# A change to a kernel

A Trainium2 kernel in raw Bass. Each change is traced through the code before it is run; then its result is given, and at the end why.

## The inputs

The reference program's inputs, by name, type and shape:

~~~text
L0_attn_x: float32 [2, 1024, 128]
L0_attn_q_w: float32 [128, 128]
L0_attn_q_b: float32 [128]
L0_attn_k_w: float32 [128, 128]
L0_attn_k_b: float32 [128]
L0_attn_v_w: float32 [128, 128]
L0_attn_v_b: float32 [128]
L0_attn_out_w: float32 [128, 128]
L0_attn_out_b: float32 [128]
L0_attn_proj: float32 [32, 8]
L0_attn_gamma: float32 [128]
L0_attn_beta: float32 [128]
L0_ffn_norm_w: float32 [128]
L0_ffn_wq: float32 [128, 2048]
L0_ffn_keys: float32 [8, 32, 2, 128]
L0_ffn_expert_down: float32 [1024, 128]
L0_ffn_expert_up: float32 [1024, 128]
L1_attn_Wq: float32 [128, 128]
L1_attn_Wk: float32 [128, 128]
L1_attn_Wv: float32 [128, 128]
L1_attn_Wo: float32 [128, 128]
L1_ffn_gate_w: float32 [15, 128]
L1_ffn_fc1_w: float32 [15, 256, 128]
L1_ffn_fc1_b: float32 [15, 256]
L1_ffn_geglu_mult: float32 [15, 128]
L1_ffn_fc2_w: float32 [15, 128, 128]
L1_ffn_fc2_b: float32 [15, 128]
L1_ffn_s_fc1_w: float32 [512, 128]
L1_ffn_s_fc1_b: float32 [512]
L1_ffn_s_geglu_mult: float32 [256]
L1_ffn_s_fc2_w: float32 [128, 256]
L1_ffn_s_fc2_b: float32 [128]
L2_attn_Wq: float32 [2, 128, 128]
L2_attn_Wk: float32 [128, 128]
L2_attn_Wv: float32 [128, 128]
L2_attn_Wo: float32 [128, 256]
L2_ffn_router_weight: float32 [32, 128]
L2_ffn_e_score_bias: float32 [32]
L2_ffn_gate_up_proj: float32 [32, 128, 128]
L2_ffn_down_proj: float32 [32, 128, 64]
L2_ffn_shared_gate_w: float32 [128, 128]
L2_ffn_shared_up_w: float32 [128, 128]
L2_ffn_shared_down_w: float32 [128, 128]
L3_attn_Wq: float32 [128, 1024]
L3_attn_Wk: float32 [128, 1024]
L3_attn_Wv: float32 [128, 1024]
L3_attn_Wg: float32 [128, 1024]
L3_attn_Wa: float32 [128, 16]
L3_attn_ba: float32 [16]
L3_attn_Wo: float32 [1024, 128]
L3_attn_gn_w: float32 [1024]
L3_attn_gn_b: float32 [1024]
L3_ffn_w_gate: float32 [352, 128]
L3_ffn_w_up: float32 [352, 128]
L3_ffn_w_down: float32 [128, 352]
~~~

## The kernel

This version passes the check below. Parts that the changes do not touch are left out, as marked.

~~~python
from contextlib import ExitStack
from itertools import zip_longest
import numpy as np
import concourse.bass as bass
from concourse import mybir
FP32 = mybir.dt.float32
FP32R = mybir.dt.float32r
BF16 = mybir.dt.bfloat16
I32 = mybir.dt.int32
ALU = mybir.AluOpType
ACT = mybir.ActivationFunctionType
AX = mybir.AxisListType
P = 128
B = 2
T = 1024
NT = B * T // P
CT = T // P
GT = 4
NG = NT // GT
# ... lines 20 to 31 left out
    fv_proj fv_squared fv_maps fv_features fv_v fv_v_out fv_scores fv_masked fv_sums fv_sums_out fv_k_tok
    fv_k_tok_out fv_state fv_state_new fv_sums_tok fv_attn fv_attn_t fv_attn_t_out fv_out fv_res fv_val fv_var
    fv_std fv_rstd fv_final fv_biased
""", """
    po_tile po_qkv po_qkv_out po_attn po_attn_t po_attn_t_out po_out po_added
""", """
# ... lines 38 to 44 stand in the diff
    dg_cols dg_rows dg_rows_act dg_rows_dve dg_v dg_v_act dg_v_dve dg_rest
    dh_w_high dh_w_low dh_proj dh_half dh_qk dh_query_decay dh_scaled dh_k_tok dh_k_tok_out dh_decayed_v dh_scores
    dh_exponents dh_exp dh_weighted dh_state dh_states dh_o dh_o_out
    do_loaded do_wg_high do_wg_low do_moments do_means do_var do_std do_gates_ps do_gates do_gated do_out do_added
""")
COUNTERS = """
# ... lines 51 to 55 left out
    xn_ready_act xn_ready xn_transposed
# ... lines 57 to 61 left out
        self.sem = sem
        self.base = 1
    def at(self, n):
        return self.base + n
    def passed(self, n):
        self.base += n
class Core:
    def __init__(self, nc, ctx):
        self.nc, self.ctx = nc, ctx
# ... lines 71 to 79 left out
        self.xn = self.keep("x_norm", [P, NT, P])
        self.xnT = self.keep("x_norm_t", [P, NT * P])
        self.stats = self.keep("norm_stats", [P, NT, 6])
        self.mv = self.keep("norm_mv", [P, NT, 2])
        self.measured = False
        self.ident = self.keep("ident", [P, P])
        self.causal = self.keep("causal", [P, P])
        self.ones = self.keep("ones", [P, P])
        self.ones_row = self.ones[0:1, :]
        self.comb_dram = nc.dram_tensor("comb_dram", (PART, B * T), FP32, kind="Internal").ap()
        self.banks = ctx.enter_context(nc.psum_tensor("bank", [P, 8, 512], FP32))
        self.bank = [self.banks[:, i, :] for i in range(8)]
    def keep(self, name, shape, dt=FP32):
        return self.ctx.enter_context(self.nc.sbuf_tensor(name, shape, dt))
    def scratch(self, ctx, name, shape, dt=FP32):
# ... lines 95 to 98 left out
def constants(k, x_dram, load=None):
# ... lines 100 to 102 left out
    with nc.Block() as block:
# ... lines 104 to 120 left out
        def _(pool):
            nc.gpsimd.memset(k.ones[:], 1.0)
            nc.gpsimd.drain()
            nc.gpsimd.affine_select(k.ident[:], k.ones[:], pattern=[[1, P]], base=0, channel_multiplier=-1,
                                    compare_op=ALU.is_equal, fill=0.0)
            nc.gpsimd.affine_select(k.causal[:], k.ones[:], pattern=[[1, P]], base=0, channel_multiplier=-1,
                                    compare_op=ALU.is_ge, fill=0.0)
    x_in.passed(16)
def measure(k, tiles):
    nc = k.nc
    for t in tiles:
        nc.vector.bn_stats(k.stats[:, t, :], k.x[:, t, :])
    nc.vector.drain()
    for t in tiles:
        nc.vector.bn_aggr(k.mv[:, t, :], k.stats[:, t, :])
    nc.vector.drain()
class Norm:
    ACT_TILE = GT - 1
    def __init__(self, k, ctx, rms_eps=None):
        s = lambda name: k.scratch(ctx, "norm_" + name, [P, NT])
        self.k, self.rms_eps, self.measured = k, rms_eps, k.measured
        k.measured = False
        self.var, self.std, self.rstd, self.shift = s("var"), s("std"), s("rstd"), s("shift")
        self.roots = 1 if rms_eps is None else 2
# ... lines 145 to 151 stand in the diff
            measure(k, range(NT))
        nc.vector.tensor_scalar_add(var[:], mv[:, :, 1], LN_EPS).then_inc(self.var_ready.sem, 1)
        dve.wait_ge(self.std_ready.sem, self.std_ready.at(1))
        nc.vector.reciprocal(rstd[:], std[:])
        nc.vector.drain()
        if self.rms_eps is not None:
            nc.vector.tensor_tensor(var[:], mv[:, :, 1], rstd[:], ALU.mult)
            nc.vector.drain()
            nc.vector.tensor_tensor(var[:], var[:], rstd[:], ALU.mult)
            nc.vector.drain()
            nc.vector.tensor_scalar_add(var[:], var[:], self.rms_eps).then_inc(self.var_ready.sem, 1)
            dve.wait_ge(self.std_ready.sem, self.std_ready.at(2))
            nc.vector.reciprocal(std[:], std[:])
            nc.vector.drain()
            nc.vector.tensor_tensor(rstd[:], rstd[:], std[:], ALU.mult)
# ... lines 167 to 172 stand in the diff
            nc.vector.tensor_scalar(k.xn[:, t, :], k.x[:, t, :], mv[:, t, 0:1], rstd[:, t:t + 1],
                                    ALU.subtract, ALU.mult).then_inc(self.xn_ready.sem, 1)
    def tensor(self, pe, groups=range(NG)):
        k, nc = self.k, self.k.nc
        for g in groups:
            for j in range(GT):
                t = g * GT + j
                if j == self.ACT_TILE:
                    pe.wait_ge(self.xn_ready_act.sem, self.xn_ready_act.at(g + 1))
                else:
# ... lines 183 to 194 stand in the diff
    def copy_turned(self, act, g):
# ... lines 196 to 207 stand in the diff
    nc = k.nc
    with ExitStack() as ctx:
        n = Norm(k, ctx, rms_eps)
        block = ctx.enter_context(nc.Block())
        @block.sync
        def _(sp):
            if load is not None:
                load(sp)
        @block.vector
        def _(dve):
            n.vector(dve)
        @block.tensor
        def _(pe):
            if turn:
                n.tensor(pe)
        @block.scalar
        def _(act):
            n.scales(act)
            for g in range(NG if turn else 0):
                n.copy_turned(act, g)
    n.passed(turn)
PK_H, PK_K, PK_TOP = 8, 32, 16
PK_E = PK_K * PK_K
RMS_EPS = 1e-5
# ... lines 232 to 239 left out
PK_UNDER = 1.0 - 2.0 ** -21
PK_PAIRS = PK_H // 2
class ProductKeys:
    def __init__(self, k, ctx, x_dram, wqT, keysT, downT, up, norm_w):
# ... lines 244 to 246 left out
        self.up = k.scratch(ctx, "pk_up", [P, PK_E // P, P])
# ... lines 248 to 250 left out
        with ExitStack() as inner:
# ... lines 252 to 254 left out
            def load(sp):
# ... lines 256 to 259 left out
                sp.dma_start(self.up[:], up.rearrange("(c p) d -> p c d", p=P)).then_inc(loaded.sem, 16)
# ... lines 261 to 266 left out
            def _(pool):
                pool.wait_ge(n_.affine.sem, n_.affine.at(1))
# ... lines 269 to 290 left out
def product_key_ffn(k, pk, load=None):
# ... lines 292 to 298 left out
     least_ready, added, below, last_paired, last_added, last_weighted) = [k.counter(n) for n in names]
# ... lines 300 to 303 left out
    with ExitStack() as ctx:
        scaled_before = pk.normed is not None
        n_ = pk.normed if scaled_before else Norm(k, ctx, RMS_EPS)
# ... lines 307 to 331 left out
        def _(pool):
            def split_low(i):
                pool.wait_ge(sim_high.sem, sim_high.at(i + 1))
                nc.gpsimd.tensor_tensor(parts2[:, i % 2, :, 1, :], sims2[:, i % 2].rearrange("p h a k -> p h (a k)"),
                                        parts2[:, i % 2, :, 0, :].bitcast(FP32), ALU.subtract).then_inc(sim_low.sem, 1)
# ... lines 337 to 345 left out
            def add_candidates(i):
                sims, best, cand = sims2[:, i % 2], best2[:, i % 2], cand2[:, i % 2]
                pool.wait_ge(best_ready.sem, best_ready.at(i + 1))
                nc.gpsimd.tensor_tensor(not_best2[:, i % 2], sims[:, :, 1, :], best[:, :, 1, 0:1].to_broadcast([P, PK_H, PK_K]),
                                        ALU.subtract).then_inc(below.sem, 1)
# ... lines 351 to 374 left out
            def add(i):
                pool.wait_ge(product_out.sem, product_out.at(i + 1))
                nc.gpsimd.tensor_tensor(k.x[:, i, :], k.x[:, i, :], halved[:, i % 2, :], ALU.add).then_inc(added.sem, 1)
# ... lines 378 to 398 left out
        def _(pe):
            def project(i):
                if i <= 1:
                    pe.wait_ge(n_.copied.sem, n_.copied.at(NG if i else 1))
                if i == 1:
                    pe.wait_ge(sim_t_out.sem, sim_t_out.at(2))
                elif i == 2:
                    pe.wait_ge(sim_high.sem, sim_high.at(2))
                elif i > 2:
                    pe.wait_ge(gelu.sem, gelu.at(2 * (i - 2)))
                nc.tensor.matmul(high_ps, k.xnT[:, i * P:(i + 1) * P], pk.simw[:], start=True, stop=True).then_inc(sim.sem, 1)
            def turn(i, e):
# ... lines 411 to 424 left out
            def hide(i, e):
                if e == 1:
                    pe.wait_ge(gelu.sem, gelu.at(2 * i + 1))
                elif i < NT - 1:
                    pe.wait_ge(sim_t_out.sem, sim_t_out.at(2 * i + 4))
                else:
                    pe.wait_ge(gelu.sem, gelu.at(2 * i))
                for c in range(NCH // 2):
                    at = e * HALF + c * P
                    ins = nc.tensor.matmul(high_ps[:, c * P:(c + 1) * P], pk.down[:, at:at + P],
                                           k.xnT[:, i * P:(i + 1) * P], start=True, stop=True)
                ins.then_inc(hidden.sem, 1)
# ... lines 437 to 522 left out
        def _(act):
            def read_sims(i):
                act.wait_ge(sim.sem, sim.at(i + 1))
                nc.scalar.copy(sims2[:, i % 2].rearrange("p h a k -> p (h a k)"), high_ps).then_inc(sim_out.sem, 1)
                nc.scalar.copy(parts2[:, i % 2, :, 0, :],
                               high_ps.rearrange("p (h n) -> p h n", h=PK_H)).then_inc(sim_high.sem, 1)
            def read_turned(i, e):
                act.wait_ge(sim_t.sem, sim_t.at(2 * i + e + 1))
                nc.scalar.copy(both[:, i % 2, heads_of(e), :].rearrange("p h n -> p (h n)"),
                               (low_ps, high_ps)[e]).then_inc(sim_t_out.sem, 1)
            def read_hidden(i, e):
                act.wait_ge(hidden.sem, hidden.at(2 * i + e + 1))
# ... lines 535 to 548 left out
            def read_least(i, e):
                act.wait_ge(rest_found.sem, rest_found.at(2 * i + e + 1))
                nc.scalar.activation(least2[:, i % 2, heads_of(e)], top[:, heads_of(e), PK_TOP - 1], ACT.Relu,
                                     scale=PK_UNDER).then_inc(least_ready.sem, 1)
# ... lines 553 to 734 left out
    def __init__(self, k, ctx, m, raw, units_dram, gate_dram, key_bias_dram=None, down_bias_dram=None):
        s = lambda name, shape: k.scratch(ctx, m.tag + "_" + name, shape)
        self.m, self.raw = m, raw
        self.gate = s("gate", [P, m.experts])
# ... lines 739 to 760 left out
        for sig in self.units_in:
# ... lines 762 to 771 left out
def experts_ffn(k, ew, load_next=None):
# ... lines 773 to 776 left out
    raw, gate, key_bias, down_bias = inp.raw, inp.gate, inp.key_bias, inp.down_bias
    E, C, U = m.experts, m.columns, m.units
# ... lines 779 to 785 left out
     rounded, hidden, down, down_out, turned, added, stored) = [k.counter(n) for n in names]
# ... lines 787 to 799 left out
    with ExitStack() as ctx:
        s = lambda name, shape, dt=FP32: k.scratch(ctx, "unit_" + name, shape, dt)
        var, std, rstd, shift = s("var", [P, NT]), s("std", [P, NT]), s("rstd", [P, NT]), s("shift", [P, NT])
# ... lines 803 to 811 left out
        unused = s("unused", [P, 2])
# ... lines 813 to 819 left out
        over = lambda a, n: a.unsqueeze(2).to_broadcast([P, n, E])
# ... lines 821 to 864 left out
        def _(pe):
            def turn_x(g):
                for j in range(GT):
                    t = g * GT + j
                    if j == ACT_TILE:
                        pe.wait_ge(xn_ready_act.sem, xn_ready_act.at(g + 1))
                    else:
                        pe.wait_ge(xn_ready.sem, xn_ready.at(g * (GT - 1) + j + 1))
                    ins = nc.tensor.transpose(norm_ps[g][:, j * P:(j + 1) * P], k.xn[:, t, :], k.ident[:])
                ins.then_inc(transposed.sem, 1)
# ... lines 875 to 895 left out
            def project(to, col, i):
                g, u = divmod(i, U)
                tokens = group_of(g)
                w_hi, w_lo = high[:, u, col:col + P], low[:, u, col:col + P]
                nc.tensor.matmul(to, w_hi, x_high[:, tokens], start=True, stop=False)
                nc.tensor.matmul(to, w_hi, x_low[:, tokens], start=False, stop=False)
                return nc.tensor.matmul(to, w_lo, x_high[:, tokens], start=False, stop=True)
# ... lines 903 to 963 left out
        def _(act):
            def normalise(t):
                nc.scalar.activation(k.xn[:, t, :], k.x[:, t, :], ACT.Identity, bias=shift[:, t:t + 1],
                                     scale=rstd[:, t:t + 1]).then_inc(xn_ready_act.sem, 1)
# ... lines 968 to 975 left out
            def exponentiate(half, tiles):
                ts = slice(tiles[0], tiles[-1] + 1)
# ... lines 978 to 991 left out
            def round_hidden(i):
                act.wait_ge(weighted.sem, weighted.at(i + 1))
                if i >= HB:
                    act.wait_ge(down.sem, down.at(i - HB + 1))
                nc.scalar.copy(hid_high[:, i % HB, :], hid[:, i % HB, :]).then_inc(rounded.sem, 1)
# ... lines 997 to 1041 left out
        def _(dve):
# ... lines 1043 to 1051 left out
            def shift_logits(half, tiles):
                ts, n = slice(tiles[0], tiles[-1] + 1), len(tiles)
# ... lines 1054 to 1058 left out
            def scale_probabilities(half, tiles):
                ts, n = slice(tiles[0], tiles[-1] + 1), len(tiles)
# ... lines 1061 to 1077 left out
            def choose(tiles):
                ts, n = slice(tiles[0], tiles[-1] + 1), len(tiles)
                nc.vector.tensor_tensor(key[:, ts, :], ranked[:, ts, :], over(top[:, ts, m.top - 1], n), ALU.is_ge)
                nc.vector.drain()
            def keep(tiles):
                ts = slice(tiles[0], tiles[-1] + 1)
                nc.vector.tensor_tensor(lg[:, ts, :], ex[:, ts, :], key[:, ts, :], ALU.mult)
                nc.vector.drain()
            def total(tiles):
                ts = slice(tiles[0], tiles[-1] + 1)
# ... lines 1088 to 1096 left out
            def weigh(g):
                ts = slice(g * GT, (g + 1) * GT)
# ... lines 1099 to 1112 left out
            def hide(i):
                nc.vector.drain()
                slot = i % COMB_SLOTS
                dve.wait_ge(comb_in[slot].sem, comb_in[slot].at(landed * (i // COMB_SLOTS + 1)))
                if i >= HB:
                    dve.wait_ge(hidden.sem, hidden.at(i - HB + 1))
                if m.biased:
                    ins = nc.vector.scalar_tensor_tensor(hid[:, i % HB, :], product_of(i), small[:, i % U, 2:3],
                                                         comb[:, slot, :], op0=ALU.mult, op1=ALU.mult)
                else:
                    ins = nc.vector.tensor_tensor(hid[:, i % HB, :], product_of(i), comb[:, slot, :], ALU.mult)
                ins.then_inc(weighted.sem, 1)
            def add(g):
                dve.wait_ge(turned.sem, turned.at(g + 1))
                xg = k.x[:, g * GT:(g + 1) * GT, :].rearrange("p t d -> p (t d)")
                nc.vector.tensor_tensor(xg, xg, out_ps[g % 2], ALU.add).then_inc(added.sem, 1)
                nc.vector.drain()
                measure(k, range(g * GT, (g + 1) * GT))
# ... lines 1131 to 1180 left out
    for sig in (var_ready, std_ready, affine, cleared):
        sig.passed(1)
    for sig in (logits, shifted, exped):
        sig.passed(2)
    for sig in (xn_ready_act, transposed, copied, x_rounded, x_low_ready, comb_ready, comb_t, comb_out, down_out, turned,
                added):
        sig.passed(NG)
    stored.passed(16 * NG)
    for slot, sig in enumerate(comb_in):
# ... lines 1190 to 1194 left out
    for sig in (gate_done, up_done, gated, product, weighted, rounded, hidden, down):
# ... lines 1196 to 1202 left out
def favor_attention(k, a):
# ... lines 1204 to 1211 left out
    H, D, M, G, V, NGR = FV_H, FV_D, FV_M, FV_G, FV_V, FV_GR
    SLOTS = 3
    with ExitStack() as ctx:
        n_ = Norm(k, ctx)
# ... lines 1216 to 1228 left out
        stats, mv = s("stats", [P, NT, 6]), s("mv", [P, NT, 2])
        var, std, rstd = s("var", [P, NT]), s("std", [P, NT]), s("rstd", [P, NT])
# ... lines 1231 to 1234 left out
        bank = k.bank
# ... lines 1236 to 1243 left out
        ENDS = (4, 8, 12, 14, 16)
        BEGINS = (0,) + ENDS[:-1]
# ... lines 1246 to 1253 left out
        def _(pool):
# ... lines 1255 to 1260 left out
            def finish(i):
                tiles = slice(BEGINS[i], ENDS[i])
                shape = [P, ENDS[i] - BEGINS[i], P]
                xs = k.xn[:, tiles, :]
                pool.wait_ge(rstd_ready.sem, rstd_ready.at(i + 1))
                nc.gpsimd.tensor_tensor(xs, xs, mv[:, tiles, 0:1].to_broadcast(shape), ALU.subtract)
                nc.gpsimd.drain()
                nc.gpsimd.tensor_tensor(xs, xs, gamma[:].unsqueeze(1).to_broadcast(shape), ALU.mult)
                nc.gpsimd.drain()
                nc.gpsimd.tensor_tensor(xs, xs, rstd[:, tiles].unsqueeze(2).to_broadcast(shape), ALU.mult)
                nc.gpsimd.drain()
                nc.gpsimd.tensor_tensor(k.x[:, tiles, :], k.x[:, tiles, :], xs, ALU.add).then_inc(final.sem, 1)
# ... lines 1273 to 1294 left out
        def _(pe):
            def project(i, g):
                pe.wait_ge(n_.copied.sem, n_.copied.at(max(g, i) + 1))
                if g >= 1:
                    pe.wait_ge(squared.sem, squared.at(2 * g + i - 1))
                nc.tensor.matmul(proj_ps[i][:], qkw[:, i, :], k.xnT[:, group(g)], start=True, stop=True).then_inc(proj.sem, 1)
# ... lines 1301 to 1414 left out
        def _(act):
            def exponentiate(i, g):
                act.wait_ge(maps.sem, maps.at(2 * g + i + 1))
                for j in range(0, NGR, 2):
                    ins = nc.scalar.activation(feats[:, i, j:j + 2, group(g)], k.banks[:, 4 + j:6 + j, :], ACT.Exp,
                                               bias=log_scale[:, 0:1], scale=float(D) ** -0.5)
# ... lines 1421 to 1556 left out
    for sig in (var_ready, std_ready, rstd_ready):
        sig.passed(len(ENDS))
    final.passed(POOLED)
    for sig in (v_ps, v_out):
        sig.passed(NG)
    for sig in (proj, squared, maps, features):
        sig.passed(2 * NG)
    for sig in (scores, masked, sums, sums_out, sums_tok, attn, attn_t, attn_t_out, out, res, val_set):
        sig.passed(NT)
    for sig in (k_tok, k_tok_out, state_ps, state_new):
# ... lines 1567 to 1569 left out
def position_attention(k, a):
    nc = k.nc
    names = ("loaded", "po_tile", "po_qkv", "po_qkv_out", "po_attn", "po_attn_t", "po_attn_t_out", "po_out", "po_added")
    loaded, tile_in, qkv, qkv_out, attn, attn_t, attn_t_out, out, added = [k.counter(n) for n in names]
    H, D = PO_H, PO_D
    with ExitStack() as ctx:
# ... lines 1576 to 1578 left out
        xt = s("xt", [P, 2, B, P])
# ... lines 1580 to 1587 left out
        norm(k, load=load)
        block = ctx.enter_context(nc.Block())
        bank = k.bank
# ... lines 1591 to 1601 left out
        def _(pe):
            def project(c, odd):
                pe.wait_ge(tile_in.sem, tile_in.at(c + 1))
                if not isinstance(c, int) or c >= 2:
                    pe.wait_ge(qkv_out.sem, qkv_out.at(c - 1))
                for b in range(B):
                    ins = nc.tensor.matmul(qkv_ps[odd][b][:, 0:3 * P], xt[:, odd, b, :], w[:], start=True, stop=True)
                ins.then_inc(qkv.sem, 1)
# ... lines 1610 to 1629 left out
        def _(act):
# ... lines 1631 to 1638 left out
            def read_turned(c):
                act.wait_ge(attn_t.sem, attn_t.at(c + 1))
                nc.scalar.copy(at_T[:].rearrange("p b d -> p (b d)"), turn_ps[:, 0:B * P]).then_inc(attn_t_out.sem, 1)
# ... lines 1642 to 1650 left out
        def _(dve):
# ... lines 1652 to 1678 left out
            def add(c):
                dve.wait_ge(out.sem, out.at(c + 1))
                for b in range(B):
                    t = b * CT + c
                    ins = nc.vector.tensor_tensor(k.x[:, t, :], k.x[:, t, :], out_ps[:, b * P:(b + 1) * P], ALU.add)
                ins.then_inc(added.sem, 1)
                nc.vector.drain()
# ... lines 1686 to 1695 left out
    for sig in (tile_in, qkv, qkv_out, attn, attn_t, attn_t_out, out, added):
# ... lines 1697 to 1699 left out
def rope_attention(k, a):
# ... lines 1701 to 1705 left out
     out_t, out_t_out, out, added) = [k.counter(n) for n in names]
    H, R = RO_H, RO_H + 1
    SCALE = float(P) ** -0.5
    with ExitStack() as ctx:
# ... lines 1710 to 1724 left out
        norm(k, load=load)
        block = ctx.enter_context(nc.Block())
        bank = k.bank
# ... lines 1728 to 1731 left out
        def _(pool):
# ... lines 1733 to 1737 left out
            with pool.Fori(0, B) as b:
                pool.wait_ge(v_ps.sem, v_ps.at(b))
                nc.gpsimd.tensor_copy(xb[:], k.xnT[:, bass.ts(b, T)]).then_inc(x_in.sem, 1)
        @block.tensor
        def _(pe):
            pe.wait_ge(loaded.sem, loaded.at(80))
            pe.wait_ge(set_up.sem, set_up.at(1))
            with pe.Fori(0, B) as b:
                pe.wait_ge(added.sem, added.at(CT * b))
# ... lines 1747 to 1777 left out
                def turn(u):
# ... lines 1779 to 1800 left out
                def turn_out(qt):
                    pe.wait_ge(normed.sem, normed.at(U * b + H * (qt + 1)))
                    pe.wait_ge(added.sem, added.at(CT * b + qt))
# ... lines 1804 to 1824 left out
        def _(act):
            with act.Fori(0, B) as b:
# ... lines 1827 to 1848 left out
                for u in range(U + 4):
                    if u >= 3 and (u - 3) % H == H - 1:
                        act.wait_ge(out_t.sem, out_t.at(CT * b + (u - 3) // H + 1))
                        nc.scalar.copy(o_T[:], bank[7][:, 0:H * P]).then_inc(out_t_out.sem, 1)
# ... lines 1853 to 1857 left out
        def _(dve):
            dve.wait_ge(loaded.sem, loaded.at(80))
            with dve.Fori(0, B) as b:
                n = 0
                for half in range(2):
                    cols = slice(half * 512, (half + 1) * 512)
# ... lines 1864 to 1906 left out
                def add(qt):
                    dve.wait_ge(out.sem, out.at(CT * b + qt + 1))
                    t = b * CT + qt
                    nc.vector.tensor_tensor(k.x[:, t, :], k.x[:, t, :], bank[7][:, 2 * P:3 * P], ALU.add).then_inc(added.sem, 1)
# ... lines 1911 to 1922 left out
    for sig in (x_in, v_ps, v_out):
        sig.passed(B)
    for sig in (proj, turned):
        sig.passed(B * 2 * R)
    for sig in (scores, maxed, exped, probs_t, low_out, summed, normed):
        sig.passed(B * U)
    high_out.passed(B * HIGH)
    for sig in (out_t, out_t_out, out, added):
        sig.passed(B * CT)
F4_I = 352
F4_BLOCK = 16
# ... lines 1934 to 1938 left out
F4_CHUNKS = [(0, P), (P, P), (2 * P, F4_I - 2 * P)]
class Fp4Scratch:
    def __init__(self, k, ctx, n):
        s = lambda name, m, dt=FP32: k.scratch(ctx, "f4_" + name, [P, m], dt)
        self.scale, self.inv = s("scale", n // F4_BLOCK), s("inv", n // F4_BLOCK)
        self.near, self.step, self.n = s("near", n), s("step", n, I32), n
def blocked(t):
    return t.rearrange("p (b e) -> p b e", e=F4_BLOCK)
def over(scale):
    return scale.unsqueeze(2).to_broadcast([P, scale.shape[1], F4_BLOCK])
def fp4_round_up(nc, f, x):
    scale, inv, near, step = f.scale[:], f.inv[:], f.near[:], f.step[:]
    nc.vector.tensor_reduce(scale, blocked(x), axis=AX.X, op=ALU.max, apply_absolute_value=True)
    nc.vector.drain()
    nc.vector.tensor_scalar(scale, scale, 1.0 / F4_MAX, F4_SCALE_MIN, ALU.mult, ALU.max)
    nc.vector.drain()
    nc.vector.reciprocal(inv, scale)
    nc.vector.drain()
    nc.vector.tensor_scalar_mul(inv, inv, F4_TIES_DOWN)
    nc.vector.drain()
    nc.vector.tensor_tensor(blocked(near), blocked(x), over(inv), ALU.mult)
    nc.vector.drain()
    nc.vector.tensor_scalar(step, near.bitcast(I32), F4_EXPONENT, None, ALU.bitwise_and)
    nc.vector.drain()
    nc.vector.tensor_scalar(step.bitcast(FP32), step.bitcast(FP32), 1.0, F4_ROUND, ALU.max, ALU.mult)
    nc.vector.drain()
    return nc.vector.tensor_tensor(near, near, step.bitcast(FP32), ALU.add)
# ... lines 1966 to 1971 left out
class Fp4Weights:
    def __init__(self, k, ctx, a):
        nc = k.nc
        self.up = k.scratch(ctx, "f4_up", [P, 2, F4_I])
        self.down = k.scratch(ctx, "f4_down", [P, 3, P])
        self.rows = k.scratch(ctx, "f4_rows", [P, 2, 3, P])
        self.cols = k.scratch(ctx, "f4_cols", [P, F4_I])
        self.k, self.dram, self.loaded = k, a, k.counter("f4_loaded")
    def load(self, sp):
        for i, name in enumerate(("f4_gate", "f4_upw")):
            for c, (at, n) in enumerate(F4_CHUNKS):
                sp.dma_start(self.rows[0:n, i, c, :], self.dram[name][at:at + n, :]).then_inc(self.loaded.sem, 16)
        sp.dma_start(self.cols[:], self.dram["f4_downw"]).then_inc(self.loaded.sem, 16)
    def quantise(self):
        k, rows, cols, loaded = self.k, self.rows, self.cols, self.loaded
        nc = k.nc
        rounded, turned = k.counter("f4_rounded"), k.counter("f4_turned")
        with ExitStack() as inner:
            f_rows, f_cols = Fp4Scratch(k, inner, 6 * P), Fp4Scratch(k, inner, F4_I)
            block = inner.enter_context(nc.Block())
            @block.gpsimd
            def _(pool):
                nc.gpsimd.memset(rows[F4_CHUNKS[2][1]:P, :, 2, :], 0.0).then_inc(loaded.sem, 16)
            @block.vector
            def _(dve):
                dve.wait_ge(loaded.sem, loaded.at(16 * 8))
                flat = rows[:].rearrange("p i c d -> p (i c d)")
                fp4(nc, f_rows, flat, flat).then_inc(rounded.sem, 1)
                fp4(nc, f_cols, cols[:], cols[:]).then_inc(rounded.sem, 1)
            @block.tensor
            def _(pe):
                pe.wait_ge(rounded.sem, rounded.at(2))
                for i in range(2):
                    for c, (at, n) in enumerate(F4_CHUNKS):
                        nc.tensor.transpose(k.bank[i][:, at:at + n], rows[0:n, i, c, :], k.ident[0:n, 0:n])
                for c, (at, n) in enumerate(F4_CHUNKS):
                    ins = nc.tensor.transpose(k.bank[2][0:n, c * P:(c + 1) * P], cols[:, at:at + n], k.ident[:])
                ins.then_inc(turned.sem, 1)
            @block.scalar
            def _(act):
                act.wait_ge(turned.sem, turned.at(1))
                for i in range(2):
                    nc.scalar.copy(self.up[:, i, :], k.bank[i][:, 0:F4_I])
                for c, (at, n) in enumerate(F4_CHUNKS):
                    nc.scalar.copy(self.down[0:n, c, :], k.bank[2][0:n, c * P:(c + 1) * P])
        loaded.passed(16 * 8)
        rounded.passed(2)
# ... lines 2019 to 2169 stand in the diff
def decay_attention(k, a):
    with ExitStack() as outer:
        keep = lambda name, shape, dt=FP32: k.scratch(outer, "de_" + name, shape, dt)
        values = keep("values", [P, DE_PAIRS, NT * P])
        stats = keep("stats", [P, DE_PAIRS * NG, 6])
# ... lines 2175 to 2178 left out
    nc.tensor.matmul(to, w_high, x_high, start=True, stop=False)
    nc.tensor.matmul(to, w_high, x_low, start=False, stop=False)
    return nc.tensor.matmul(to, w_low, x_high, start=False, stop=True)
def decay_heads(k, a, x_parts, values, stats):
    nc = k.nc
    D, NP, H = DE_D, DE_PAIRS, DE_H
# ... lines 2185 to 2197 left out
    (out_loaded, wg_high_ready, wg_low_ready, moments, means, var_ready, std_ready, gates_ps, gates, gated, out,
     added) = [k.counter(n) for n in names]
    GROUPS = (0, 2, 1, 3)
    CUM_HIGH, CUM_LOW, DEC_HIGH, DEC_LOW = [slice(i * H, (i + 1) * H) for i in range(4)]
    with ExitStack() as ctx:
        n_ = Norm(k, ctx)
# ... lines 2204 to 2210 left out
        cols = s("cols", [P, NT, P])
# ... lines 2212 to 2223 left out
        G = NP * B
        mv, mom = s("mv", [P, G, 2]), s("mom", [P, 2, G])
        avg, var, std = s("avg", [P, 2, G]), s("var", [P, G]), s("std", [P, G])
        scale, shift = s("scale", [P, NP, B]), s("shift", [P, NP, B])
# ... lines 2228 to 2230 left out
        sg = k.xnT[:].rearrange("p (m n) -> p m n", m=4)
# ... lines 2232 to 2235 left out
        bank = k.bank
# ... lines 2237 to 2239 left out
        flat = lambda t: t[:].rearrange("p t h -> p (t h)")
# ... lines 2241 to 2255 left out
        def _(pool):
# ... lines 2257 to 2263 left out
            nc.gpsimd.tensor_tensor(wv_low[:], wv[:], wv_high[:].bitcast(FP32), ALU.subtract).then_inc(wv_low_ready.sem, 1)
# ... lines 2265 to 2267 left out
            def split_weights(p):
                pool.wait_ge(w_high_ready.sem, w_high_ready.at(p + 1))
                nc.gpsimd.tensor_tensor(w_low[:, p % 2, :], w[:, p, :], w_high[:, p % 2, :].bitcast(FP32),
                                        ALU.subtract).then_inc(w_low_ready.sem, 1)
# ... lines 2272 to 2289 left out
            nc.gpsimd.tensor_tensor(wv_low[:], wg, wv_high[:].bitcast(FP32), ALU.subtract).then_inc(wg_low_ready.sem, 1)
        @block.tensor
        def _(pe):
            def make_logits(g):
                pe.wait_ge(n_.copied.sem, n_.copied.at(g + 1))
# ... lines 2295 to 2299 left out
            def sum_logs():
                pe.wait_ge(alpha_ready.sem, alpha_ready.at(1))
                nc.tensor.matmul(gate_bank[:, 0:NT * H], k.causal[:], la[:], start=True, stop=True)
                nc.tensor.matmul(gate_bank[:, NT * H:2 * NT * H], k.ones[:], la[:], start=True, stop=True).then_inc(cum.sem, 1)
# ... lines 2304 to 2406 left out
            def project_out(m):
                g, i = divmod(m, NP)
                pe.wait_ge(gated.sem, gated.at(m + 1))
                if i == 0 and g >= 2:
                    pe.wait_ge(added.sem, added.at(g - 1))
# ... lines 2412 to 2457 left out
            pe.wait_ge(moments.sem, moments.at(1))
# ... lines 2459 to 2465 left out
        def _(act):
# ... lines 2467 to 2471 left out
            def round_weights(p):
                if p >= 2:
                    act.wait_ge(proj.sem, proj.at(2 * NG * (p - 1)))
                nc.scalar.copy(w_high[:, p % 2, :], w[:, p, :]).then_inc(w_high_ready.sem, 1)
            def tanh_half(n):
                for i, ps in enumerate((query_ps, key_ps)):
                    act.wait_ge(proj.sem, proj.at(2 * n + i + 1))
                    nc.scalar.activation(th[:, i, :], ps[:], ACT.Tanh, scale=0.5).then_inc(half.sem, 1)
            def read_keys(n):
# ... lines 2481 to 2483 left out
                nc.scalar.copy(ktok[:], key_ps[:]).then_inc(k_tok_out.sem, 1)
            def decay_scores(n):
                p, q, g = place(n)
                for h in range(2):
# ... lines 2488 to 2490 left out
                    for j in range(GT):
                        t = g * GT + j
                        ins = nc.scalar.activation(ex[:, n % 2, h, j * P:(j + 1) * P], exp_ps[h][:, j * P:(j + 1) * P], ACT.Exp,
                                                   bias=ncum[:, t, 2 * p + h:2 * p + h + 1])
                    ins.then_inc(exped.sem, 1)
            def read_attention(n):
                p, q, g = place(n)
                act.wait_ge(o_ps_ready.sem, o_ps_ready.at(n + 1))
                nc.scalar.copy(values[:, p, g * 512:(g + 1) * 512], o_ps[:]).then_inc(o_out.sem, 1)
            def open_gates(m):
                act.wait_ge(gates_ps.sem, gates_ps.at(m + 1))
                if m >= AHEAD:
                    act.wait_ge(gated.sem, gated.at(m - AHEAD + 1))
                nc.scalar.activation(sg[:, m % AHEAD, :], gates_banks[m % AHEAD][:], ACT.Tanh, scale=0.5).then_inc(gates.sem, 1)
# ... lines 2505 to 2564 left out
        def _(dve):
# ... lines 2566 to 2643 left out
            def add(g):
                dve.wait_ge(out.sem, out.at(NP * (g + 1)))
                xs = k.x[:, g * GT:(g + 1) * GT, :].rearrange("p t d -> p (t d)")
                nc.vector.tensor_tensor(xs, xs, out_banks[g % 2][:], ALU.add).then_inc(added.sem, 1)
                nc.vector.drain()
                measure(k, range(g * GT, (g + 1) * GT))
# ... lines 2650 to 2719 left out
    for sig in (wg_high_ready, wg_low_ready, moments, means, var_ready, std_ready):
        sig.passed(1)
    added.passed(NG)
    for sig in (gates_ps, gates, gated, out):
        sig.passed(NG * NP)
    for sig in (x_high, x_low, rows_ps):
        sig.passed(NG)
    for sig in (wv_high_ready, wv_low_ready, logits, absolute, soft, alpha_ready, cum, cols_ready, rest_ready):
        sig.passed(1)
    for sig in (decays, rows_act, rows_dve):
# ... lines 2730 to 2733 left out
    for sig in (v_act, v_dve):
        sig.passed(NT)
    for sig in (w_high_ready, w_low_ready):
        sig.passed(NP)
    for sig in (query_decay, scaled, k_tok, k_tok_out, v_decayed, scores, state_ps, states, o_ps_ready, o_out):
        sig.passed(NU)
    for sig in (proj, half, qk_ready, exponents, exped, weighted):
        sig.passed(2 * NU)
def program(nc, a, out):
    with ExitStack() as ctx:
        k = Core(nc, ctx)
        f4 = Fp4Weights(k, ctx, a)
# ... lines 2746 to 2777 left out
def lay_out(inputs):
# ... lines 2779 to 2790 left out
    mult = np.concatenate([f["L1_ffn_geglu_mult"], f["L1_ffn_s_geglu_mult"].reshape(2, P)])
# ... lines 2792 to 2798 left out
    gate = np.concatenate([gu[:, :, 0].reshape(16, P, P), f["L2_ffn_shared_gate_w"][None]])
    up = np.concatenate([gu[:, :, 1].reshape(16, P, P), f["L2_ffn_shared_up_w"][None]])
# ... lines 2801 to 2848 left out
~~~

## The check

Each version is built for the chip and then run in the instruction-level simulator with its race detector on. The run must end, and the outputs must be finite and agree with the reference within bounds. A version can fail by a data race, a semaphore race, a deadlock, NaN or inf, wrong values, a read of memory that it has not written, or a refusal by the build. The simulator fills memory that was never written with NaN and refuses most reads of bytes that still belong to an earlier tile. The race detector takes semaphore waits and drains, with what follows from them, as order. Queue order serves between TensorE's matmuls and transposes, except in the row-tile case below; on another engine it does not order a compute instruction's write after an earlier compute instruction's read, whatever the distance. It also counts as data races, when nothing orders them, two engines on one PSUM bank and 32-partition quadrant, reads included; two matmuls from different row tiles of one tiling mode into one bank and quadrant; and two Pool instructions in which different Q7 cores both read or both write the same 16 partitions, the cores being counted from each operand's start partition. A wait on an engine's compute instruction covers its earlier compute instructions. Most reads of SBUF or PSUM bytes last written under another tensor's name are refused, padding included.

## Change 1, to the kernel above

~~~diff
--- before.py
+++ after.py
@@ -38,7 +38,7 @@
     ro_x_in ro_proj ro_turned ro_v ro_v_out ro_scores ro_max ro_exp ro_probs_t ro_probs_t_low ro_probs_t_high
     ro_sum ro_norm ro_out_t ro_out_t_copied ro_out ro_added
 """, """
-    f4_x_rounded f4_x_t f4_x_copied f4_tiles f4_products f4_gated f4_h f4_h_up f4_h_rounded f4_h_t f4_h_t_out
+    f4_x_rounded f4_x_t f4_x_copied f4_x_up f4_products f4_gated f4_h f4_h_up f4_h_rounded f4_h_t f4_h_t_out
     f4_out f4_added
 """, """
     dg_x_high dg_x_low dg_wv_high dg_wv_low dg_set dg_logits dg_abs dg_soft dg_alpha dg_cum dg_diff dg_decays
@@ -145,7 +145,7 @@
         self.var_ready, self.std_ready, self.affine = [k.counter("norm_" + n) for n in ("var_ready", "std_ready", "affine")]
         self.xn_ready_act, self.xn_ready = k.counter("xn_ready_act"), k.counter("xn_ready")
         self.transposed, self.copied = k.counter("xn_transposed"), k.counter("xnT_copied")
-    def vector(self, dve):
+    def moments(self, dve):
         k, nc, mv = self.k, self.k.nc, self.k.mv
         var, std, rstd, shift = self.var, self.std, self.rstd, self.shift
         if not self.measured:
@@ -167,6 +167,9 @@
             nc.vector.drain()
         nc.vector.scalar_tensor_tensor(shift[:], mv[:, :, 0], -1.0, rstd[:], op0=ALU.mult,
                                        op1=ALU.mult).then_inc(self.affine.sem, 1)
+    def vector(self, dve):
+        k, nc, mv, rstd = self.k, self.k.nc, self.k.mv, self.rstd
+        self.moments(dve)
         for t in range(NT):
             if t % GT == self.ACT_TILE:
                 continue
@@ -183,12 +186,15 @@
                     pe.wait_ge(self.xn_ready.sem, self.xn_ready.at(g * (GT - 1) + j + 1))
                 ins = nc.tensor.transpose(k.bank[g][:, j * P:(j + 1) * P], k.xn[:, t, :], k.ident[:])
             ins.then_inc(self.transposed.sem, 1)
-    def scales(self, act):
-        k, nc = self.k, self.k.nc
+    def roots_of(self, act):
+        nc = self.k.nc
         for r in range(self.roots):
             act.wait_ge(self.var_ready.sem, self.var_ready.at(r + 1))
             nc.scalar.activation(self.std[:], self.var[:], ACT.Sqrt).then_inc(self.std_ready.sem, 1)
         act.wait_ge(self.affine.sem, self.affine.at(1))
+    def scales(self, act):
+        k, nc = self.k, self.k.nc
+        self.roots_of(act)
         for t in range(self.ACT_TILE, NT, GT):
             nc.scalar.activation(k.xn[:, t, :], k.x[:, t, :], ACT.Identity, bias=self.shift[:, t:t + 1],
                                  scale=self.rstd[:, t:t + 1]).then_inc(self.xn_ready_act.sem, 1)
@@ -196,12 +202,12 @@
         k = self.k
         act.wait_ge(self.transposed.sem, self.transposed.at(g + 1))
         k.nc.scalar.copy(k.xnT[:, g * 512:(g + 1) * 512], k.bank[g][:]).then_inc(self.copied.sem, 1)
-    def passed(self, turn=True):
+    def passed(self, turn=True, act=NG, dve=NT - NG):
         self.var_ready.passed(self.roots)
         self.std_ready.passed(self.roots)
         self.affine.passed(1)
-        self.xn_ready.passed(NT - NG)
-        self.xn_ready_act.passed(NG)
+        self.xn_ready.passed(dve)
+        self.xn_ready_act.passed(act)
         self.transposed.passed(NG * turn)
         self.copied.passed(NG * turn)
 def norm(k, rms_eps=None, load=None, turn=True):
@@ -2019,151 +2025,187 @@
         turned.passed(1)
 def fp4_ffn(k, f4):
     nc = k.nc
-    norm(k, turn=False)
-    names = ("f4_x_rounded", "f4_x_t", "f4_x_copied", "f4_tiles", "f4_products", "f4_gated", "f4_h", "f4_h_up", "f4_h_rounded",
-             "f4_h_t", "f4_h_t_out", "f4_out", "f4_added")
-    (x_rounded, x_t, x_copied, tiles, products, gated, hidden, h_up, h_rounded, h_t, h_t_out, out, added) = [
+    names = ("f4_x_up", "f4_x_rounded", "f4_x_t", "f4_x_copied", "f4_products", "f4_gated", "f4_h", "f4_h_up",
+             "f4_h_rounded", "f4_h_t", "f4_h_t_out", "f4_out", "f4_added")
+    (x_up, x_rounded, x_t, x_copied, products, gated, hidden, h_up, h_rounded, h_t, h_t_out, out, added) = [
         k.counter(n) for n in names]
     S = 2
     NS = NT // S
     W = S * F4_I
+    GW = GT * P
+    ON_DVE = GT - 1
     with ExitStack() as ctx:
         s = lambda name, shape: k.scratch(ctx, "f4_" + name, shape)
-        f_x = Fp4Scratch(k, ctx, NT * P)
+        n_ = Norm(k, ctx)
+        f_x = [Fp4Scratch(k, ctx, GW) for _ in range(2)]
         f_h = [Fp4Scratch(k, ctx, W) for _ in range(2)]
-        xt = s("xt", [P, S * P])
-        sg, h, hq = s("sg", [P, S, F4_I]), s("h", [P, S, F4_I]), s("hq", [P, S, F4_I])
+        sg, h, hq = s("sg", [P, S, F4_I]), s("h", [P, S, F4_I]), s("hq", [P, 2, S, F4_I])
         hT = s("ht", [P, S, 3, P])
+        unused = s("unused", [P, 1])
         block = ctx.enter_context(nc.Block())
         bank = k.bank
+        x_of = lambda g: k.xn[:, g * GT:(g + 1) * GT, :].rearrange("p t d -> p (t d)")
+        hq_of = lambda i: hq[:, i % 2].rearrange("p s d -> p (s d)")
         @block.gpsimd
         def _(pool):
-            def take(i):
-                pool.wait_ge(products.sem, products.at(i))
-                nc.gpsimd.tensor_copy(xt[:], k.xnT[:, bass.ts(i, S * P)]).then_inc(tiles.sem, 1)
-            def round_off(i, odd):
-                f = f_h[odd]
+            def round_x(g):
+                f = f_x[g % 2]
+                pool.wait_ge(x_up.sem, x_up.at(g + 1))
+                nc.gpsimd.tensor_tensor(f.near[:], f.near[:], f.step[:].bitcast(FP32), ALU.subtract)
+                nc.gpsimd.drain()
+                nc.gpsimd.tensor_tensor(blocked(x_of(g)), blocked(f.near[:]), over(f.scale[:]),
+                                        ALU.mult).then_inc(x_rounded.sem, 1)
+            def round_hidden(i):
+                f = f_h[i % 2]
                 pool.wait_ge(h_up.sem, h_up.at(i + 1))
                 nc.gpsimd.tensor_tensor(f.near[:], f.near[:], f.step[:].bitcast(FP32), ALU.subtract)
                 nc.gpsimd.drain()
-                pool.wait_ge(h_t.sem, h_t.at(i))
-                nc.gpsimd.tensor_tensor(blocked(hq[:].rearrange("p s d -> p (s d)")), blocked(f.near[:]), over(f.scale[:]),
+                if i >= 2:
+                    pool.wait_ge(h_t.sem, h_t.at(i - 1))
+                nc.gpsimd.tensor_tensor(blocked(hq_of(i)), blocked(f.near[:]), over(f.scale[:]),
                                         ALU.mult).then_inc(h_rounded.sem, 1)
-            pool.wait_ge(x_copied.sem, x_copied.at(NG))
-            take(0)
-            take(1)
-            take(2)
-            round_off(0, 0)
-            with pool.Fori(1, NS // 2 - 1) as j:
-                take(2 * j + 1)
-                round_off(2 * j - 1, 1)
-                take(2 * j + 2)
-                round_off(2 * j, 0)
-            take(NS - 1)
-            round_off(NS - 3, 1)
-            round_off(NS - 2, 0)
-            round_off(NS - 1, 1)
+            for g in range(3):
+                round_x(g)
+            for i in range(NS - 1):
+                round_hidden(i)
+                if i == 1:
+                    round_x(3)
         @block.tensor
         def _(pe):
-            for g in range(NG):
+            def turn_x(g):
                 pe.wait_ge(x_rounded.sem, x_rounded.at(g + 1))
+                if g >= 1:
+                    pe.wait_ge(x_copied.sem, x_copied.at(g))
                 for j in range(GT):
-                    ins = nc.tensor.transpose(bank[g][:, j * P:(j + 1) * P], k.xn[:, g * GT + j, :], k.ident[:])
+                    ins = nc.tensor.transpose(bank[7][:, j * P:(j + 1) * P], k.xn[:, g * GT + j, :], k.ident[:])
                 ins.then_inc(x_t.sem, 1)
             def project(i):
-                pe.wait_ge(tiles.sem, tiles.at(i + 1))
-                pe.wait_ge(hidden.sem, hidden.at(i))
+                pe.wait_ge(x_copied.sem, x_copied.at(i * S // GT + 1))
                 for j in range(S):
+                    if i >= 1:
+                        pe.wait_ge(hidden.sem, hidden.at(S * (i - 1) + j + 1))
                     for w in range(2):
-                        ins = nc.tensor.matmul(bank[2 * w + j][:, 0:F4_I], xt[:, j * P:(j + 1) * P], f4.up[:, w, :],
-                                               start=True, stop=True)
-                ins.then_inc(products.sem, 1)
-            def finish(i):
+                        ins = nc.tensor.matmul(bank[2 * w + j][:, 0:F4_I], k.xnT[:, (i * S + j) * P:(i * S + j + 1) * P],
+                                               f4.up[:, w, :], start=True, stop=True)
+                    ins.then_inc(products.sem, 1)
+            def turn_hidden(i):
                 pe.wait_ge(h_rounded.sem, h_rounded.at(i + 1))
-                pe.wait_ge(h_t_out.sem, h_t_out.at(i))
+                pe.wait_ge(h_t_out.sem, h_t_out.at(S * i))
                 for j in range(S):
                     for c, (at, n) in enumerate(F4_CHUNKS):
-                        ins = nc.tensor.transpose(bank[4 + j][0:n, c * P:(c + 1) * P], hq[:, j, at:at + n], k.ident[:])
+                        ins = nc.tensor.transpose(bank[4 + j][0:n, c * P:(c + 1) * P], hq[:, i % 2, j, at:at + n], k.ident[:])
                 ins.then_inc(h_t.sem, 1)
-                pe.wait_ge(h_t_out.sem, h_t_out.at(i + 1))
-                pe.wait_ge(added.sem, added.at(i))
+            def lower(i):
                 for j in range(S):
+                    pe.wait_ge(h_t_out.sem, h_t_out.at(S * i + j + 1))
+                    if j == 0 and i >= 1:
+                        pe.wait_ge(added.sem, added.at(i))
                     for c, (at, n) in enumerate(F4_CHUNKS):
                         ins = nc.tensor.matmul(bank[6][:, j * P:(j + 1) * P], hT[0:n, j, c, :], f4.down[0:n, c, :],
                                                start=(c == 0), stop=(c == 2))
                 ins.then_inc(out.sem, 1)
+            turn_x(0)
             project(0)
+            turn_x(1)
+            turn_x(2)
             project(1)
-            with pe.Fori(0, NS - 2) as i:
-                project(i + 2)
-                finish(i)
-            finish(NS - 2)
-            finish(NS - 1)
+            for i in range(NS):
+                if i + 2 < NS:
+                    project(i + 2)
+                if i >= 1:
+                    lower(i - 1)
+                turn_hidden(i)
+                if i == 1:
+                    turn_x(3)
+            lower(NS - 1)
         @block.scalar
         def _(act):
-            for g in range(NG):
+            def copy_x(g):
                 act.wait_ge(x_t.sem, x_t.at(g + 1))
-                nc.scalar.copy(k.xnT[:, g * 512:(g + 1) * 512], bank[g][:]).then_inc(x_copied.sem, 1)
+                nc.scalar.copy(k.xnT[:, g * GW:(g + 1) * GW], bank[7][:]).then_inc(x_copied.sem, 1)
             def gate(i):
-                act.wait_ge(products.sem, products.at(i + 1))
-                act.wait_ge(hidden.sem, hidden.at(i))
                 for j in range(S):
-                    ins = nc.scalar.activation(sg[:, j, :], bank[j][:, 0:F4_I], ACT.Silu)
-                ins.then_inc(gated.sem, 1)
-            def transposed(i):
+                    act.wait_ge(products.sem, products.at(S * i + j + 1))
+                    if i >= 1:
+                        act.wait_ge(hidden.sem, hidden.at(S * (i - 1) + j + 1))
+                    nc.scalar.activation(sg[:, j, :], bank[j][:, 0:F4_I], ACT.Silu).then_inc(gated.sem, 1)
+            def read_turned(i):
                 act.wait_ge(h_t.sem, h_t.at(i + 1))
+                if i >= 1:
+                    act.wait_ge(out.sem, out.at(i))
+                n = F4_CHUNKS[2][1]
                 for j in range(S):
                     nc.scalar.copy(hT[:, j, 0:2, :].rearrange("p c d -> p (c d)"), bank[4 + j][:, 0:2 * P])
-                    n = F4_CHUNKS[2][1]
-                    ins = nc.scalar.copy(hT[0:n, j, 2, :], bank[4 + j][0:n, 2 * P:3 * P])
-                ins.then_inc(h_t_out.sem, 1)
+                    nc.scalar.copy(hT[0:n, j, 2, :], bank[4 + j][0:n, 2 * P:3 * P]).then_inc(h_t_out.sem, 1)
+            n_.roots_of(act)
+            for t in range(ON_DVE, NT):
+                nc.scalar.activation(k.xn[:, t, :], k.x[:, t, :], ACT.Identity, bias=n_.shift[:, t:t + 1],
+                                     scale=n_.rstd[:, t:t + 1]).then_inc(n_.xn_ready_act.sem, 1)
+            nc.scalar.activation(unused[:], k.ones[:, 0:1], ACT.Silu)
+            copy_x(0)
             gate(0)
+            copy_x(1)
+            copy_x(2)
             gate(1)
-            with act.Fori(0, NS - 2) as i:
-                gate(i + 2)
-                transposed(i)
-            transposed(NS - 2)
-            transposed(NS - 1)
+            for i in range(NS):
+                if i + 2 < NS:
+                    gate(i + 2)
+                read_turned(i)
+                if i == 1:
+                    copy_x(3)
         @block.vector
         def _(dve):
-            flat = k.xn[:].rearrange("p t d -> p (t d)")
-            fp4_round_up(nc, f_x, flat)
-            nc.vector.drain()
-            nc.vector.tensor_tensor(f_x.near[:], f_x.near[:], f_x.step[:].bitcast(FP32), ALU.subtract)
-            nc.vector.drain()
-            for g in range(NG):
-                cols, blocks = slice(g * 512, (g + 1) * 512), slice(g * 512 // F4_BLOCK, (g + 1) * 512 // F4_BLOCK)
-                nc.vector.tensor_tensor(blocked(flat[:, cols]), blocked(f_x.near[:, cols]), over(f_x.scale[:, blocks]),
-                                        ALU.mult).then_inc(x_rounded.sem, 1)
+            def round_x_up(g):
+                dve.wait_ge(n_.xn_ready_act.sem, n_.xn_ready_act.at((g + 1) * GT - ON_DVE))
+                if g >= 2:
+                    dve.wait_ge(x_rounded.sem, x_rounded.at(g - 1))
+                fp4_round_up(nc, f_x[g % 2], x_of(g)).then_inc(x_up.sem, 1)
+            def hide(i):
+                for j in range(S):
+                    dve.wait_ge(gated.sem, gated.at(S * i + j + 1))
+                    nc.vector.tensor_tensor(h[:, j, :], sg[:, j, :], bank[2 + j][:, 0:F4_I],
+                                            ALU.mult).then_inc(hidden.sem, 1)
+                nc.vector.drain()
+                if 2 <= i:
+                    dve.wait_ge(h_rounded.sem, h_rounded.at(i - 1))
+                fp4_round_up(nc, f_h[i % 2], h[:].rearrange("p s d -> p (s d)")).then_inc(h_up.sem, 1)
+            def round_last(i):
+                f = f_h[i % 2]
+                nc.vector.drain()
+                nc.vector.tensor_tensor(f.near[:], f.near[:], f.step[:].bitcast(FP32), ALU.subtract)
+                nc.vector.drain()
+                dve.wait_ge(h_t.sem, h_t.at(i - 1))
+                nc.vector.tensor_tensor(blocked(hq_of(i)), blocked(f.near[:]), over(f.scale[:]),
+                                        ALU.mult).then_inc(h_rounded.sem, 1)
             def add(i):
                 dve.wait_ge(out.sem, out.at(i + 1))
-                xs = k.x[:, bass.ds(i * S, S), :] if not isinstance(i, int) else k.x[:, i * S:(i + 1) * S, :]
-                xs = xs.rearrange("p t d -> p (t d)")
+                xs = k.x[:, i * S:(i + 1) * S, :].rearrange("p t d -> p (t d)")
                 nc.vector.scalar_tensor_tensor(xs, bank[6][:, 0:S * P], 0.5, xs, op0=ALU.mult,
                                                op1=ALU.add).then_inc(added.sem, 1)
-            def step(i, odd):
-                dve.wait_ge(gated.sem, gated.at(i + 1))
-                for j in range(S):
-                    ins = nc.vector.tensor_tensor(h[:, j, :], sg[:, j, :], bank[2 + j][:, 0:F4_I], ALU.mult)
-                ins.then_inc(hidden.sem, 1)
-                nc.vector.drain()
-                if not isinstance(i, int):
-                    dve.wait_ge(h_rounded.sem, h_rounded.at(i - 1))
-                fp4_round_up(nc, f_h[odd], h[:].rearrange("p s d -> p (s d)")).then_inc(h_up.sem, 1)
-                nc.vector.drain()
-            step(0, 0)
-            step(1, 1)
-            add(0)
-            with dve.Fori(1, NS // 2) as j:
-                step(2 * j, 0)
-                add(2 * j - 1)
-                step(2 * j + 1, 1)
-                add(2 * j)
+            n_.moments(dve)
+            for t in range(ON_DVE):
+                nc.vector.tensor_scalar(k.xn[:, t, :], k.x[:, t, :], k.mv[:, t, 0:1], n_.rstd[:, t:t + 1],
+                                        ALU.subtract, ALU.mult)
+            nc.vector.drain()
+            for g in range(3):
+                round_x_up(g)
+            for i in range(NS):
+                hide(i)
+                if i == 1:
+                    round_x_up(3)
+                if i == NS - 1:
+                    round_last(i)
+                if i >= 2:
+                    add(i - 2)
+            add(NS - 2)
             add(NS - 1)
-    for sig in (x_rounded, x_t, x_copied):
+    n_.passed(turn=False, act=NT - ON_DVE, dve=0)
+    for sig in (x_up, x_rounded, x_t, x_copied):
         sig.passed(NG)
-    for sig in (tiles, products, gated, hidden, h_up, h_rounded, h_t, h_t_out, out, added):
+    for sig in (h_up, h_rounded, h_t, out, added):
         sig.passed(NS)
+    for sig in (products, gated, hidden, h_t_out):
+        sig.passed(S * NS)
 DE_H, DE_D = 16, 64
 DE_PAIRS = DE_H // 2
 DE_EPS = 1e-5
~~~

### Trace

1. Hunks in order.
- Names: `f4_tiles` becomes `f4_x_up`.
- `Norm.vector` splits into `moments` and `vector`; `scales` splits into `roots_of` and `scales`.
- `passed` takes `act` and `dve` counts.
- `fp4_ffn` is rewritten with unrolled loops. It touches `f_x` (two of 512 columns), `hq` (two slots), `unused`, `k.xn`, `k.xnT`, and bank 7 for turned x. Banks 0-3 hold products, 4-5 turned hidden, 6 the output.
- Semaphores: `x_up`, `x_rounded` and `h_rounded` come from DVE and Pool; `products`, `gated`, `hidden` and `h_t_out` now count per j.
- New helpers include `round_last(i)` on DVE, and the closing `passed` counts change.

2. Norm split. Does `moments` still have its names? It binds `k, nc, mv` and `var, std, rstd, shift`, and ends with the increment of `affine`. `vector` rebinds `mv, rstd` and calls it. `roots_of` uses only `nc`. In the new user DVE writes xn tiles 0-2 and drains, while ACT writes tiles 3..15 after waiting for `affine`: 13 increments. `passed(turn=False, act=NT - ON_DVE, dve=0)` gives 13 and 0, so the counts agree.

3. x rounding. `xn_ready_act.at((g + 1) * GT - ON_DVE)` is 1, 5, 9, 13 for g = 0..3, that is tiles 3, 7, 11, 15, each the last of its group. Can `f_x[0]` be overwritten at g=2 while Pool reads it? DVE waits `x_rounded.at(1)`, which Pool raises on the last instruction of `round_x(0)`. At g=3 it waits at(2), for `f_x[1]`. Pool writes `x_of(g)` after `x_up`, raised by the last DVE instruction of the round, so DVE's reads of xn are covered. Only Pool raises `x_rounded`.

4. Turning x in bank 7. `turn_x(g)` waits `x_rounded.at(g + 1)` and, for g>=1, `x_copied.at(g)`, so the ACT read of bank 7 is over before it is rewritten. `project(i)` waits `x_copied.at(i * S // GT + 1)`: i=0,1 need 1, i=2 needs 2, i=6,7 need 4. Those are the right groups.

5. Products. `project(i)`, j writes banks j and 2+j after `hidden.at(S * (i - 1) + j + 1)`. For i=1, j=0 that is hidden 1: DVE has read bank 2, and had itself waited for `gated` 1, so ACT has read bank 0. The same wait in `gate` protects `sg`. For i=7, j=1 it is hidden 14. This holds throughout.

6. h on DVE. `hide(i)` writes `h` after the previous `fp4_round_up` read it, with drains after the multiply that reads x. The drain after the products precedes the reduce. `add(i - 2)` touches x tiles no other instruction in flight uses; ACT's normalising reads finished before via `xn_ready_act`.

7. Turned hidden and output. `turn_hidden(i)` waits `h_t_out.at(S * i)`: banks 4 and 5 are free. `read_turned(i)` waits `out.at(i)`, so hT is free. `lower(i)` waits `h_t_out` per j and `added.at(i)` for bank 6. In bank 6 the j=0 chain is complete before the j=1 start, and clearing the written bits leaves its data, as the Trainium skill's page on PSUM states. These close.

8. Deadlock? First trips: PE turn_x(0), project(0), turn_x(1), turn_x(2), project(1), which waits for hidden 1. DVE reaches hide(0) after x rounds 0-2, which need from Pool only x_rounded 1. Middle, PE i=1: project(3) needs hidden 5 and 6; DVE hide(2) follows round_x_up(3), which waits for x_rounded 2, already given. turn_x(3) needs x_rounded 4; Pool does `round_x(3)` after `round_hidden(1)`. Last: lower(6) needs added 6, from add(5) after `round_last(7)`, which needs h_t 6, from turn_hidden(5) at PE i=5. lower(7) needs added 7, from add(6), which needs out 7. No cycle.

9. Pool's hidden rounding. For i>=2 it waits `h_t.at(i - 1)`, so turn_hidden(i-2) has read the `hq` slot. DVE reuses `f_h[i % 2]` in hide(i) after `h_rounded.at(i - 1)`; for i=7 that is 6, so `round_hidden(5)` is finished with `f_h[1]`. Pool runs `range(NS - 1)`, i = 0..6, giving seven increments of `h_rounded`.

10. The eighth increment. `round_last(7)` on DVE ends `ALU.mult).then_inc(h_rounded.sem, 1)`. So the counter now has two incrementing engines. Must Pool's seventh come before DVE's? What DVE waits for before that increment:
- hide(7): `gated` 15 and 16, and `h_rounded.at(6)`.
- round_last: `h_t.at(6)`, met by turn_hidden(5), which needed `h_rounded.at(6)`.
- add(4), run at i=6, waits for out 5, from lower(4).

None requires `round_hidden(6)`. Does `gated` 16 carry it? gate(7) needs products 16 and hidden 14. project(7) is issued at PE i=5, ahead of turn_hidden(5), and needs hidden 14, from hide(6). ACT at i=5 runs gate(7) after read_turned(4). None waits on Pool's seventh; the first instruction that does is turn_hidden(6), later on PE.

11. Consequence. With six from Pool, PE's `pe.wait_ge(h_rounded.sem, h_rounded.at(i + 1))` at i=6 asks for the seventh. It can be met by Pool's `round_hidden(6)` or by DVE's `round_last(7)`. If DVE's came first, PE would read `hq[:, 0]` while Pool still writes it. By likely timing Pool's two operations finish well before DVE's whole hide(7), so numbers would come out right, but no wait secures it. Data placement itself is sound: the `hq[:, 1]` write is ordered by h_t 6. The fault is in the count.

12. Remaining places. `unused` is written by a Silu over `k.ones[:, 0:1]` and never read. `f_x` halves, `xt` goes and `hq` doubles, so growth is small. Pool's operands are all in SBUF. Final counts: products, gated, hidden and h_t_out 16 each; h_up, h_rounded, h_t, out and added 8 each; x ones 4. They match.

13. Weighing. Build, progress and values look right. The certain fault, independent of timing, is `h_rounded` raised by unordered Pool and DVE instructions with a PE wait for seven between them. The detector would be expected to name it as a semaphore race; the data race on `hq[:, 0]` is its second face. The forecast is a failure by semaphore race.

Verdict before the run: it fails with a semaphore race (chance of passing: 5 in 100).

### Result

The version failed with a semaphore race.

~~~text
SemaphoreRace: DVE (I-22350) increments semaphore 135:pk_second__or__units_low_pool__or__fv_sums__or__ro_probs_t__or__f4_h_rounded__or__dg_alpha from 112 to 113 and is not ordered after PE (I-21940)'s wait for it >= 112, which can be met by Pool (I-21758) (incremented it to 112) and also by this update: on hardware the wait may pass after either.
~~~

## Trying a fix

Steps 10, 11 and 13 found it: DVE I-22350 is the increment in `round_last(7)`, 112 to 113; Pool I-21758 is `round_hidden(6)`; PE I-21940 is the wait in `turn_hidden(6)`. The repair puts DVE's increment after Pool's seventh.

~~~diff
--- before.py
+++ after.py
@@ -2175,4 +2175,5 @@
                 nc.vector.tensor_tensor(f.near[:], f.near[:], f.step[:].bitcast(FP32), ALU.subtract)
                 nc.vector.drain()
+                dve.wait_ge(h_rounded.sem, h_rounded.at(i))
                 dve.wait_ge(h_t.sem, h_t.at(i - 1))
                 nc.vector.tensor_tensor(blocked(hq_of(i)), blocked(f.near[:]), over(f.scale[:]),
~~~

With i = 7 the new wait asks for seven, which only Pool can supply, so DVE's increment follows every increment that the wait in `turn_hidden(6)` counts. Pool's `round_hidden(6)` needs `h_up` 7 from `hide(6)` and `h_t` 5, both independent of `round_last(7)`, so no cycle arises. Counts and space stay the same. The remaining risk is another fault that the first one hid; the recount of banks and slots shows none. Chance of passing: 92 in 100.

The patched version passed the check.

The run confirms that the new wait orders the two increments; the patched version was not run on a chip. The patch cures the fault and keeps the last rounding on DVE. It gives up the freedom of DVE's last multiply to run beside `round_hidden(6)`. Waiting for `h_t.at(i)` in place of `h_t.at(i - 1)` would also serve by the code, since `turn_hidden(6)` raises that count after its wait.

## Why change 1 failed

For a wait for at least a count, an increment that it did not count is safe when it is ordered after the wait, or after the increments that the wait counted. The message states the failing side: a wait that may pass "after either".

In the kernel before the change Pool made all eight roundings, so the counter had one source.

A chip could give wrong results. Engines run in parallel and synchronize only through semaphores, as the Trainium skill states, so an early DVE increment would let PE transpose `hq[:, 0]` while Pool still writes it. That order was not run; in the run Pool's increment came first.

The trace in hindsight. The forecast was right. Step 10 decided it: it listed DVE's last waits ahead of its increment and found that none needs Pool's seventh. Step 12's "growth is small" is off, since halving `f_x` frees more than doubling `hq` takes. Step 11's "By likely timing" is a guess about speed; the run shows only that Pool came first. The result settles the doubt whether another wait ordered the two engines: none did. The second face named, the early `hq[:, 0]` read, is closed in the patched version, where DVE's increment can come only after Pool's seventh. The message does not report that data race separately.

To carry over. When a change lets a second engine increment a semaphore, as by moving one trip of a loop to it, take each wait on that semaphore in turn. Check that every increment which the wait does not count is ordered, directly or through others, after the wait or after the increments that the wait counts.
